# A change to a kernel

A Trainium2 kernel in raw Bass. Each change is traced through the code before it is run; then its result is given, and at the end why.

## The inputs

From the reference program:

~~~python
kernel_name = 'mk_adj_resnorm_d4_adj_r2_c228e2'
~~~

The reference program's inputs, by name, type and shape:

~~~text
x: float32 [4096, 64]
adj: int32 [4096, 4096]
L0_gnn_entity_embs: float32 [4096, 64]
L0_gnn_W: float32 [64, 64]
L0_gnn_a: float32 [128, 1]
L1_gnn_W: float32 [64, 64]
L1_gnn_a: float32 [128, 1]
L2_gnn_a: float32 [128, 1]
L3_gnn_a: float32 [128, 1]
~~~

## The kernel

This version passes the check below.

~~~python
from contextlib import ExitStack
import concourse.bass as bass
from concourse import mybir
ALU = mybir.AluOpType
ACT = mybir.ActivationFunctionType
AX = mybir.AxisListType
F32 = mybir.dt.float32
BF16 = mybir.dt.bfloat16
U8 = mybir.dt.uint8
I32 = mybir.dt.int32
RMAX = bass.bass_isa.ReduceOp.max
P = 128
SLOPE = (0.2, 0.2, 0.01, 0.2)
ELU, NONE, RELU = "elu", "none", "relu"
OUTPUT = (ELU, ELU, NONE, RELU)
EPS = 1e-5
TINY = 1e-38
MAGIC = float(0x5F3759DF)
def build(nc, x, adj, ent, W0, a0, W1, a1, a2, a3, out):
    N, F = x.shape
    NB = N // P
    SB = 4
    NS = NB // SB
    CW = SB * P
    F1 = F + 1
    RING = 4
    CHUNK = 1024
    NCH = N // CHUNK
    LAYERS = 4
    ctx = ExitStack()
    with ctx:
        def sb(name, shape, dt):
            return ctx.enter_context(nc.sbuf_tensor(name, shape, dt))
        def ps(name):
            return ctx.enter_context(nc.psum_tensor(name, [P, 512], F32))
        def sem(name):
            return ctx.enter_context(nc.semaphore(name))
        h = [sb("h0", [P, NB, F1], F32), sb("h1", [P, NB, F1], F32)]
        agg = sb("agg", [P, NB, F1], F32)
        tmp = sb("tmp", [P, NB, F1], F32)
        identf = sb("identf", [P, P], F32)
        identb = sb("identb", [P, P], BF16)
        onesf = sb("onesf", [P, P], F32)
        picks = sb("picks", [65, P], BF16)
        wmat = sb("wmat", [F, 2, F], F32)
        acol = sb("acol", [F, LAYERS, 2], F32)
        arep = sb("arep", [F, P], F32)
        wt = sb("wt", [F, 2, F], F32)
        wrow = sb("wrow", [P, LAYERS, 2, F], F32)
        E = sb("E", [F1, 2, F1], F32)
        colsum = sb("colsum", [F1, P], F32)
        meanrow = sb("meanrow", [P, F1], F32)
        scol = sb("scol", [P, NB], F32)
        dcol = sb("dcol", [P, NB], F32)
        ycol = sb("ycol", [P, NB], F32)
        st = sb("st", [P, 8, NB], F32)
        ext = sb("ext", [P, 4], F32)
        exta = sb("exta", [P, 4], F32)
        drow = sb("drow", [P, N], F32)
        nat = sb("nat", [P, 2, SB, N], BF16)
        junk = sb("junk", [P, CHUNK], BF16)
        rmax = sb("rmax", [P, SB, NCH], F32)
        sm = sb("sm", [P, 8, SB], F32)
        diag = sb("diag", [P, 2, SB, P], F32)
        xrow = sb("xrow", [P, CW], F32)
        s2hi = sb("s2hi", [65, CW], BF16)
        s2r = sb("s2r", [65, CW], F32)
        s2mid = sb("s2mid", [65, CW], BF16)
        s2rows = sb("s2rows", [65, CW], BF16)
        U = sb("U", [P, RING, CW], F32)
        stg = sb("stg", [P, 2, NB, CW], U8)
        numT = sb("numT", [F1, CW], F32)
        Wp = [ps(f"Wp{i}") for i in range(RING)]
        acc = ps("acc")
        rowp = [ps("rowp0"), ps("rowp1")]
        natp = ps("natp")
        maskT = nc.dram_tensor("maskT", [NB, P, N], U8, kind="Internal").ap()
        loaded = sem("loaded")
        consts = sem("consts")
        setup_pe = sem("setup_pe")
        setup_dve = sem("setup_dve")
        setup_act = sem("setup_act")
        hready = sem("hready")
        stored = [sem("stored0"), sem("stored1")]
        out_ready = sem("out_ready")
        adj_v = adj.rearrange("(p b) j -> b p j", b=NB)
        nat_j = nat[:, :, :, :].rearrange("p h k (j b) -> p h k b j", b=NB)
        drow_b = drow[:, :].rearrange("p (j b) -> p b j", b=NB)
        x_v = x.rearrange("(p b) f -> p b f", b=NB)
        ent_v = ent.rearrange("(p b) f -> p b f", b=NB)
        out_v = out.rearrange("(p b) f -> p b f", b=NB)
        mask_v = maskT.rearrange("b p i -> p b i")
        L = []
        for l in range(LAYERS):
            L.append({n: sem(f"{n}_{l}") for n in (
                "ext_ready", "ext_all", "diag_d", "drow_mm", "drow_ok", "cs_mm", "cs_ok", "mr_mm", "mr_ok",
                "landed0", "landed1", "landed2", "landed3", "landed4", "landed5", "landed6", "landed7",
                "binned", "diag_ok", "rows_mm", "rows_ev", "res_ok", "rows_ok", "turned", "saved",
                "w_full", "u_full", "p_full", "acc_full", "numt_ok", "nat_mm", "agg_ok",
                "elu_in", "elu_out", "layer")})
        block = ctx.enter_context(nc.Block())
        def src(l):
            return 1 if l == 0 else (l + 1) % 2
        def res(l):
            return 0 if l == 0 else (l + 1) % 2
        def dst(l):
            return 0 if l == 0 else l % 2
        @block.sync
        def _(sp):
            sp.dma_start(h[0][:, :, 0:F], x_v).then_inc(loaded, 16)
            sp.dma_start(h[1][:, :, 0:F], ent_v).then_inc(loaded, 16)
            sp.dma_start(wmat[:, 0, :], W0).then_inc(loaded, 16)
            sp.dma_start(wmat[:, 1, :], W1).then_inc(loaded, 16)
            for l, a in enumerate((a0, a1, a2, a3)):
                for t in range(2):
                    sp.dma_start(acol[:, l, t:t + 1], a[F * t:F * t + F, :]).then_inc(loaded, 16)
            for half in range(2):
                sp.sem_inc(stored[half], 16)
            for l in range(LAYERS):
                S = L[l]
                with sp.Fori(0, N - 2 * CW + 1, 2 * CW) as i0:
                    for half in range(2):
                        sp.wait_ge(S["saved"], i0 + (half + 1) * CW)
                        sp.dma_start(mask_v[:, :, bass.ds(i0 + half * CW, CW)], stg[:, half]).then_inc(
                            stored[half], 16)
            sp.wait_ge(L[LAYERS - 1]["layer"], 1)
            sp.dma_start(out_v, h[dst(LAYERS - 1)][:, :, 0:F]).then_inc(out_ready, 16)
            sp.wait_ge(out_ready, 16)
            for half in range(2):
                sp.wait_ge(stored[half], 16 + 16 * NS // 2 * LAYERS)
        @block.gpsimd
        def _(pool):
            nc.gpsimd.memset(identf[:], 0.0).then_inc(consts, 1)
            pool.wait_ge(consts, 1)
            nc.gpsimd.affine_select(out=identf[:], in_=identf[:], compare_op=ALU.not_equal, fill=1.0, base=0,
                                    pattern=[[-1, P]], channel_multiplier=1).then_inc(consts, 1)
            for l in range(LAYERS):
                S = L[l]
                def load(s, half):
                    for k in range(SB):
                        pool.dma_start(nat[:, half, k, :], adj_v[s * SB + k]).then_inc(
                            S[f"landed{half * SB + k}"], 16)
                if l:
                    pool.wait_ge(L[l - 1]["layer"], 1)
                load(0, 0)
                pool.wait_ge(S["ext_ready"], 1)
                nc.gpsimd.partition_all_reduce(exta[:, 0:2], ext[:, 0:2], P, RMAX).then_inc(S["ext_all"], 1)
                with pool.Fori(0, NS // 2) as J:
                    pool.wait_ge(S["turned"], J * 2 * NB + NB)
                    load(J * 2 + 1, 1)
                    pool.wait_ge(S["turned"], J * 2 * NB + 2 * NB)
                    load((J * 2 + 2) % NS, 0)
        @block.tensor
        def _(pe):
            pe.wait_ge(setup_dve, 1)
            for m in range(2):
                nc.tensor.matmul(rowp[0][0:F, F * m:F * m + F], wmat[:, m, :], identf[0:F, 0:F],
                                 start=True, stop=True).then_inc(setup_pe, 1)
            for l in range(LAYERS):
                for t in range(2):
                    n = 2 * l + t
                    pe.wait_ge(setup_dve, 2 + n)
                    rhs = wt[:, l, :] if l < 2 else identf[0:F, 0:F]
                    nc.tensor.matmul(rowp[1][:, 0:F], arep[:, :], rhs, start=True, stop=True).then_inc(setup_pe, 1)
            for l in range(LAYERS):
                S = L[l]
                V = h[src(l)]
                e = E[:, 1 if l == 1 else 0, :]
                pe.wait_ge(hready, l + 1)
                pe.sem_inc(S["turned"], NB)
                for b in range(NB):
                    mm = nc.tensor.matmul(natp[0:F1, 0:P], V[:, b, :], onesf[:, :], start=(b == 0), stop=(b == NB - 1))
                mm.then_inc(S["cs_mm"], 1)
                pe.wait_ge(S["cs_ok"], 1)
                nc.tensor.matmul(natp[:, 0:F1], colsum[:, :], e, start=True, stop=True).then_inc(S["mr_mm"], 1)
                for c in range(N // CW):
                    pe.wait_ge(S["diag_d"], c + 1)
                    if c >= 2:
                        pe.wait_ge(S["drow_ok"], c - 1)
                    nc.tensor.matmul(rowp[c % 2][:, :], onesf[:, :], diag[:, c % 2], start=True, stop=True).then_inc(
                        S["drow_mm"], 1)
                with pe.Fori(0, NS // 2) as J:
                    for half in range(2):
                        s = J * 2 + half
                        pe.wait_ge(S["diag_ok"], s + 1)
                        for q in range(2):
                            mm = nc.tensor.matmul(rowp[q][:, :], onesf[:, :], diag[:, q], start=True, stop=True)
                        mm.then_inc(S["rows_mm"], 1)
                        pe.wait_ge(S["binned"], s * SB + SB)
                        for t in range(NB + 3):
                            if t < NB:
                                for k in range(SB):
                                    mm = nc.tensor.matmul(Wp[t % RING][:, P * k:P * k + P], nat_j[:, half, k, t, :],
                                                          identb[:, :], start=(k == 0), stop=True,
                                                          skip_group_check=True)
                                mm.then_inc(S["turned"], 1)
                            if 0 <= t - 1 < NB:
                                if t == 1:
                                    pe.wait_ge(S["rows_ok"], s + 1)
                                pe.wait_ge(S["saved"], (s * NB + t) * (CW // NB))
                                nc.tensor.matmul(Wp[(t - 1) % RING][:, :], picks[:, :], s2rows[:, :], start=False,
                                                 stop=True, skip_group_check=True).then_inc(S["w_full"], 1)
                            if 0 <= t - 3 < NB:
                                b = t - 3
                                pe.wait_ge(S["p_full"], s * NB + b + 1)
                                mm = nc.tensor.matmul(acc[0:F1, :], V[:, b, :], U[:, b % RING, :], start=(b == 0),
                                                      stop=(b == NB - 1))
                        mm.then_inc(S["acc_full"], 1)
                        pe.wait_ge(S["numt_ok"], s + 1)
                        for k in range(SB):
                            mm = nc.tensor.matmul(natp[:, F1 * k:F1 * k + F1], numT[:, P * k:P * k + P], e,
                                                  start=True, stop=True)
                        mm.then_inc(S["nat_mm"], 1)
        @block.scalar
        def _(act):
            for l in range(LAYERS):
                S = L[l]
                act.wait_ge(S["cs_mm"], 1)
                nc.scalar.activation(colsum[:, :], natp[0:F1, 0:P], ACT.Copy).then_inc(S["cs_ok"], 1)
                act.wait_ge(S["mr_mm"], 1)
                nc.scalar.activation(meanrow[:, :], natp[:, 0:F1], ACT.Copy).then_inc(S["mr_ok"], 1)
                for c in range(N // CW):
                    act.wait_ge(S["drow_mm"], c + 1)
                    nc.scalar.activation(drow_b[:, SB * c:SB * c + SB, :],
                                         rowp[c % 2][:, :].rearrange("p (b j) -> p b j", b=SB), ACT.Copy).then_inc(
                        S["drow_ok"], 1)
                with act.Fori(0, NS // 2) as J:
                    for half in range(2):
                        s = J * 2 + half
                        act.wait_ge(stored[half], 16 * NS // 2 * l + 16 * J + 16)
                        act.wait_ge(S["rows_mm"], s + 1)
                        nc.scalar.activation(s2hi[:, :], rowp[0][0:65, :], ACT.Copy).then_inc(S["rows_ev"], 1)
                        nc.scalar.activation(s2rows[0:1, :], rowp[0][0:1, :], ACT.Copy).then_inc(S["rows_ev"], 1)
                        nc.scalar.activation(xrow[:, :], rowp[1][:, :], ACT.Copy).then_inc(S["rows_ev"], 1)
                        for t in range(NB + 2):
                            if t < NB:
                                act.wait_ge(S["turned"], s * NB + t + 1 + NB)
                                nc.scalar.activation(stg[:, half, t, :], Wp[t % RING][:, :], ACT.Relu,
                                                     bias=1.0).then_inc(S["saved"], CW // NB)
                            if t >= 2:
                                b = t - 2
                                act.wait_ge(S["u_full"], s * NB + b + 1)
                                nc.scalar.activation(U[:, b % RING, :], U[:, b % RING, :], ACT.Exp,
                                                     bias=dcol[:, b:b + 1]).then_inc(S["p_full"], 1)
                        act.wait_ge(S["acc_full"], s + 1)
                        nc.scalar.activation(numT[:, :], acc[0:F1, :], ACT.Copy).then_inc(S["numt_ok"], 1)
                        act.wait_ge(S["nat_mm"], s + 1)
                        nc.scalar.activation(agg[:, bass.ts(s, SB), :],
                                             natp[:, 0:SB * F1].rearrange("p (k f) -> p k f", k=SB),
                                             ACT.Copy).then_inc(S["agg_ok"], 1)
                if OUTPUT[l] == ELU:
                    act.wait_ge(S["elu_in"], 1)
                    nc.scalar.activation(tmp[:, :, 0:F], tmp[:, :, 0:F], ACT.Exp).then_inc(S["elu_out"], 1)
        @block.vector
        def _(dve):
            v = nc.vector
            def then_drain(_):
                dve.drain()
            def rows_of(col, n):
                return col.unsqueeze(2).to_broadcast([P, n, F])
            def scores(l):
                for t, (node, col) in enumerate(((h[res(l)], scol), (h[src(l)], dcol))):
                    v.tensor_tensor(tmp[:, :, 0:F], node[:, :, 0:F],
                                    wrow[:, l, t, :].unsqueeze(1).to_broadcast([P, NB, F]), ALU.mult)
                    dve.drain()
                    v.tensor_reduce(col[:, :], tmp[:, :, 0:F], AX.X, ALU.add)
                    dve.drain()
                v.tensor_scalar(ycol[:, :], dcol[:, :], -(1.0 - SLOPE[l]), None, ALU.mult)
                v.tensor_reduce(ext[:, 0:1], dcol[:, :], AX.X, ALU.max)
                v.tensor_reduce(ext[:, 1:2], dcol[:, :], AX.X, ALU.min, negate=True)
                dve.drain().then_inc(L[l]["ext_ready"], 1)
            v.memset(onesf[:], 1.0)
            v.memset(picks[:], 0.0)
            v.memset(s2rows[:], 0.0)
            for b in range(2):
                v.memset(h[b][:, :, F:F1], 1.0)
            dve.drain()
            for r in (0, 32, 64):
                v.memset(picks[r:r + 1, :], 1.0)
            dve.wait_ge(consts, 2)
            v.tensor_copy(identb[:], identf[:])
            dve.wait_ge(loaded, 16 * 12)
            for m in range(2):
                v.tensor_copy(E[:, m, :], identf[0:F1, 0:F1])
            dve.drain()
            v.tensor_copy(E[0:F, 1, 0:F], wmat[:, 1, :])
            dve.drain().then_inc(setup_dve, 1)
            dve.wait_ge(setup_pe, 2)
            v.tensor_copy(wt[:, :, :], rowp[0][0:F, 0:2 * F].rearrange("p (m f) -> p m f", m=2))
            for l in range(LAYERS):
                for t in range(2):
                    n = 2 * l + t
                    v.tensor_scalar(arep[:, :], onesf[0:F, :], acol[:, l, t:t + 1], None, ALU.mult)
                    dve.drain().then_inc(setup_dve, 1)
                    dve.wait_ge(setup_pe, 3 + n)
                    v.tensor_copy(wrow[:, l, t, :], rowp[1][:, 0:F])
                    dve.drain()
            scores(0)
            dve.drain().then_inc(hready, 1)
            for l in range(LAYERS):
                S = L[l]
                slope = SLOPE[l]
                for c in range(NB // SB):
                    if c >= 2:
                        dve.wait_ge(S["drow_mm"], c - 1)
                    v.tensor_tensor(diag[:, c % 2], identf[:, :].unsqueeze(1).to_broadcast([P, SB, P]),
                                    dcol[:, SB * c:SB * c + SB].unsqueeze(2).to_broadcast([P, SB, P]),
                                    ALU.mult).then_inc(S["diag_d"], 1)
                dve.wait_ge(S["ext_all"], 1)
                v.tensor_tensor(ext[:, 2:3], exta[:, 0:1], exta[:, 1:2], ALU.add)
                dve.drain()
                v.tensor_scalar(ext[:, 3:4], ext[:, 2:3], -2.0, -256.0, ALU.mult, ALU.add)
                v.tensor_scalar(exta[:, 2:3], exta[:, 1:2], -1.0, None, ALU.mult)
                dve.drain()
                dve.wait_ge(S["drow_ok"], N // CW)
                dve.wait_ge(S["drow_mm"], N // CW)
                def binarise(half, k, turn):
                    dve.wait_ge(S[f"landed{half * SB + k}"], turn)
                    v.tensor_scalar(nat[:, half, k, :], nat[:, half, k, :], 0.0, ext[:, 3:4], ALU.is_le, ALU.mult)
                    dve.drain().then_inc(S["binned"], 1)
                def row_max(half, k, c):
                    dve.drain()
                    v.tensor_tensor_reduce(junk[:, :], nat[:, half, k, CHUNK * c:CHUNK * c + CHUNK],
                                           drow[:, CHUNK * c:CHUNK * c + CHUNK], 1.0, -3.0e38, ALU.add, ALU.max,
                                           rmax[:, k, c:c + 1])
                def row_terms(s):
                    dve.drain()
                    v.tensor_reduce(sm[:, 0, :], rmax[:, :, :], AX.X, ALU.max)
                    dve.drain()
                    v.tensor_scalar(sm[:, 1, :], sm[:, 0, :], exta[:, 2:3], None, ALU.max)
                    dve.drain()
                    sc = scol[:, bass.ts(s, SB)]
                    v.tensor_tensor(sm[:, 2, :], sm[:, 1, :], sc, ALU.add)
                    dve.drain()
                    v.scalar_tensor_tensor(out=sm[:, 3, :], in0=sm[:, 2, :], scalar=slope, in1=sm[:, 2, :],
                                           op0=ALU.mult, op1=ALU.max)
                    dve.drain()
                    v.scalar_tensor_tensor(out=sm[:, 4, :], in0=sc, scalar=slope, in1=sm[:, 3, :],
                                           op0=ALU.mult, op1=ALU.subtract)
                    v.tensor_scalar(sm[:, 5, :], sc, 1.0 - slope, None, ALU.mult)
                    dve.drain()
                    v.tensor_tensor(diag[:, :, :, :].rearrange("p q k j -> p (q k) j"),
                                    identf[:, :].unsqueeze(1).to_broadcast([P, 2 * SB, P]),
                                    sm[:, 4:6, :].rearrange("p q k -> p (q k)").unsqueeze(2).to_broadcast(
                                        [P, 2 * SB, P]), ALU.mult).then_inc(S["diag_ok"], 1)
                for k in range(SB):
                    binarise(0, k, 16)
                    for c in range(NCH):
                        row_max(0, k, c)
                row_terms(0)
                with dve.Fori(0, NS // 2) as J:
                    for half in range(2):
                        s = J * 2 + half
                        dve.wait_ge(S["rows_ev"], 3 * s + 3)
                        v.tensor_tensor(s2r[:, :], rowp[0][0:65, :], s2hi[:, :], ALU.subtract)
                        dve.drain()
                        v.tensor_copy(s2mid[:, :], s2r[:, :])
                        dve.drain()
                        v.tensor_copy(s2rows[32:33, :], s2mid[32:33, :])
                        v.tensor_tensor(s2rows[64:65, :], s2r[64:65, :], s2mid[64:65, :], ALU.subtract)
                        dve.drain().then_inc(S["rows_ok"], 1)
                        for t in range(NB):
                            dve.wait_ge(S["w_full"], s * NB + t + 1)
                            v.scalar_tensor_tensor(out=U[:, t % RING, :], in0=xrow[:, :], scalar=ycol[:, t:t + 1],
                                                   in1=Wp[t % RING][:, :], op0=ALU.max,
                                                   op1=ALU.add).then_inc(S["u_full"], 1)
                            if t % 8 == 0:
                                binarise(1 - half, t // 8, 16 * J + (16 if half == 0 else 32))
                            if t % 2 == 1:
                                row_max(1 - half, t // 8, t % 8 // 2)
                        row_terms((s + 1) % NS)
                dve.wait_ge(S["agg_ok"], NS)
                dve.wait_ge(S["mr_ok"], 1)
                den = agg[:, :, F:F1].rearrange("p b o -> p (b o)")
                v.tensor_scalar(st[:, 0, :], den, 0.0, None, ALU.is_le)
                dve.drain()
                v.tensor_tensor(tmp[:, :, :], st[:, 0, :].unsqueeze(2).to_broadcast([P, NB, F1]),
                                meanrow[:, :].unsqueeze(1).to_broadcast([P, NB, F1]), ALU.mult)
                dve.drain()
                v.tensor_tensor(agg[:, :, :], agg[:, :, :], tmp[:, :, :], ALU.add)
                dve.drain()
                v.reciprocal(st[:, 1, :], den)
                dve.drain()
                A = agg[:, :, 0:F]
                Z = tmp[:, :, 0:F]
                H = h[res(l)][:, :, 0:F]
                v.tensor_tensor(A, A, rows_of(st[:, 1, :], NB), ALU.mult)
                dve.drain()
                if l == 0:
                    v.tensor_tensor(A, A, H, ALU.add)
                    dve.drain()
                if OUTPUT[l] == ELU:
                    v.tensor_scalar(Z, A, 0.0, None, ALU.min)
                    dve.drain().then_inc(S["elu_in"], 1)
                    dve.wait_ge(S["elu_out"], 1)
                    v.scalar_tensor_tensor(out=A, in0=A, scalar=0.0, in1=Z, op0=ALU.max, op1=ALU.add)
                    dve.drain()
                    v.scalar_tensor_tensor(out=A, in0=A, scalar=-1.0, in1=H, op0=ALU.add, op1=ALU.add)
                elif OUTPUT[l] == RELU:
                    v.scalar_tensor_tensor(out=A, in0=A, scalar=0.0, in1=H, op0=ALU.max, op1=ALU.add)
                else:
                    v.tensor_tensor(A, A, H, ALU.add)
                dve.drain()
                v.tensor_reduce(st[:, 2, :], A, AX.X, ALU.add)
                dve.drain()
                v.tensor_scalar(st[:, 3, :], st[:, 2, :], 1.0 / F, None, ALU.mult)
                dve.drain()
                v.tensor_tensor(A, A, rows_of(st[:, 3, :], NB), ALU.subtract)
                dve.drain()
                v.tensor_tensor(Z, A, A, ALU.mult)
                dve.drain()
                v.tensor_reduce(st[:, 4, :], Z, AX.X, ALU.add)
                dve.drain()
                v.tensor_scalar(st[:, 5, :], st[:, 4, :], 1.0 / F, EPS, ALU.mult, ALU.add)
                dve.drain()
                v.tensor_scalar(st[:, 6, :].bitcast(I32), st[:, 5, :].bitcast(I32), 1, None,
                                ALU.logical_shift_right)
                dve.drain()
                v.tensor_scalar(st[:, 7, :].bitcast(I32), st[:, 6, :].bitcast(I32), -1.0, MAGIC, ALU.mult, ALU.add)
                dve.drain()
                for _ in range(4):
                    v.tensor_tensor(st[:, 6, :], st[:, 7, :], st[:, 7, :], ALU.mult)
                    dve.drain()
                    v.scalar_tensor_tensor(out=st[:, 6, :], in0=st[:, 6, :], scalar=-0.5, in1=st[:, 5, :],
                                           op0=ALU.mult, op1=ALU.mult)
                    dve.drain()
                    v.scalar_tensor_tensor(out=st[:, 7, :], in0=st[:, 6, :], scalar=1.5, in1=st[:, 7, :],
                                           op0=ALU.add, op1=ALU.mult)
                    dve.drain()
                v.tensor_tensor(h[dst(l)][:, :, 0:F], A, rows_of(st[:, 7, :], NB), ALU.mult)
                dve.drain().then_inc(S["layer"], 1)
                if l + 1 < LAYERS:
                    scores(l + 1)
                    dve.drain().then_inc(hready, 1)
_INS = ["x", "adj", "L0_gnn_entity_embs", "L0_gnn_W", "L0_gnn_a", "L1_gnn_W", "L1_gnn_a", "L2_gnn_a", "L3_gnn_a"]
def kernel(**inputs):
    import numpy as _np
    import concourse.bacc as _bacc
    from concourse import mybir as _mybir
    from concourse.bass_utils import run_bass_kernel_spmd as _run
    nc = _bacc.Bacc("TRN2", target_bir_lowering=False, num_devices=1)
    arrays, args = {}, []
    for name in _INS:
        a = _np.ascontiguousarray(inputs[name])
        arrays[f"in_{name}_dram"] = a
        args.append(nc.dram_tensor(f"in_{name}_dram", a.shape, _mybir.dt.from_np(a.dtype), kind="ExternalInput").ap())
    shape = inputs["x"].shape
    res = nc.dram_tensor("out_dram", shape, _mybir.dt.float32, kind="ExternalOutput").ap()
    build(nc, *args, res)
    r = _run(nc, [arrays], core_ids=[0])
    return r.results[0]["out_dram"]
~~~

## The check

Each version is built for the chip and then run in the instruction-level simulator with its race detector on. The run must end, and the outputs must be finite and agree with the reference within bounds. A version can fail by a data race, a semaphore race, a deadlock, NaN or inf, wrong values, a read of memory that it has not written, or a refusal by the build. The simulator fills memory that was never written with NaN and refuses most reads of bytes that still belong to an earlier tile. The race detector takes semaphore waits and drains, with what follows from them, as order. Queue order serves between TensorE's matmuls and transposes, except in the row-tile case below; on another engine it does not order a compute instruction's write after an earlier compute instruction's read, whatever the distance. It also counts as data races, when nothing orders them, two engines on one PSUM bank and 32-partition quadrant, reads included; two matmuls from different row tiles of one tiling mode into one bank and quadrant; and two Pool instructions in which different Q7 cores both read or both write the same 16 partitions, the cores being counted from each operand's start partition. A wait on an engine's compute instruction covers its earlier compute instructions. Most reads of SBUF or PSUM bytes last written under another tensor's name are refused, padding included.

## Change 1, to the kernel above

~~~diff
--- before.py
+++ after.py
@@ -14,6 +14,8 @@
 ELU, NONE, RELU = "elu", "none", "relu"
 OUTPUT = (ELU, ELU, NONE, RELU)
 EPS = 1e-5
+ROWS_AT = (2, 4, 14, 22)
+FAST_RANGE = 60.0
 TINY = 1e-38
 MAGIC = float(0x5F3759DF)
 def build(nc, x, adj, ent, W0, a0, W1, a1, a2, a3, out):
@@ -27,6 +29,10 @@
     CHUNK = 1024
     NCH = N // CHUNK
     LAYERS = 4
+    HALF = N // 2
+    TR = 4
+    MR = 8
+    HB = NB // 2
     ctx = ExitStack()
     with ctx:
         def sb(name, shape, dt):
@@ -70,18 +76,27 @@
         U = sb("U", [P, RING, CW], F32)
         stg = sb("stg", [P, 2, NB, CW], U8)
         numT = sb("numT", [F1, CW], F32)
+        numF = sb("numF", [P, HALF], F32)
+        choice = sb("choice", [P, 1], I32)
+        qcol = sb("qcol", [P, NB], F32)
+        wcol = sb("wcol", [P, NB], F32)
+        rcol = sb("rcol", [P, NB], F32)
+        VW = sb("VW", [P, NB, F], F32)
+        MT = sb("MT", [F, 2 * F], F32)
+        EF = sb("EF", [P, 2, F1], F32)
+        T = nat[:, 0].rearrange("p k j -> p (k j)").bitcast(F32).rearrange("p (t i) -> p t i", t=TR)
+        mring = stg[:, 0].rearrange("p b i -> p (b i)").rearrange("p (t i) -> p t i", i=HALF)
         Wp = [ps(f"Wp{i}") for i in range(RING)]
         acc = ps("acc")
         rowp = [ps("rowp0"), ps("rowp1")]
         natp = ps("natp")
-        maskT = nc.dram_tensor("maskT", [NB, P, N], U8, kind="Internal").ap()
+        maskT = nc.dram_tensor("maskT", [P, NB * N], U8, kind="Internal").ap()
         loaded = sem("loaded")
         consts = sem("consts")
         setup_pe = sem("setup_pe")
         setup_dve = sem("setup_dve")
         setup_act = sem("setup_act")
         hready = sem("hready")
-        stored = [sem("stored0"), sem("stored1")]
         out_ready = sem("out_ready")
         adj_v = adj.rearrange("(p b) j -> b p j", b=NB)
         nat_j = nat[:, :, :, :].rearrange("p h k (j b) -> p h k b j", b=NB)
@@ -89,15 +104,17 @@
         x_v = x.rearrange("(p b) f -> p b f", b=NB)
         ent_v = ent.rearrange("(p b) f -> p b f", b=NB)
         out_v = out.rearrange("(p b) f -> p b f", b=NB)
-        mask_v = maskT.rearrange("b p i -> p b i")
-        L = []
-        for l in range(LAYERS):
-            L.append({n: sem(f"{n}_{l}") for n in (
-                "ext_ready", "ext_all", "diag_d", "drow_mm", "drow_ok", "cs_mm", "cs_ok", "mr_mm", "mr_ok",
-                "landed0", "landed1", "landed2", "landed3", "landed4", "landed5", "landed6", "landed7",
-                "binned", "diag_ok", "rows_mm", "rows_ev", "res_ok", "rows_ok", "turned", "saved",
-                "w_full", "u_full", "p_full", "acc_full", "numt_ok", "nat_mm", "agg_ok",
-                "elu_in", "elu_out", "layer")})
+        mask_v = maskT.rearrange("p (b i) -> p b i", b=NB)
+        first_path_sem = sem("paths")
+        path = {n: sem(n) for n in (
+            "diag_d", "drow_mm", "drow_ok", "cs_mm", "cs_ok", "mr_mm", "mr_ok",
+            "landed0", "landed1", "landed2", "landed3", "landed4", "landed5", "landed6", "landed7",
+            "binned", "diag_ok", "rows_mm", "rows_ev", "rows_ok", "turned", "saved", "stored0", "stored1",
+            "w_full", "u_full", "p_full", "acc_full", "numt_ok", "nat_mm", "agg_ok",
+            "f_in", "f_exp", "f_vw", "f_diag", "f_rmm", "f_row", "f_t", "f_pv", "f_num",
+            "f_nat") + tuple(f"f_mask{i}" for i in range(MR))}
+        L = [path | {n: sem(f"{n}_{l}") for n in (
+            "ext_ready", "ext_all", "choice", "elu_in", "elu_out", "layer", "left", "go")} for l in range(LAYERS)]
         block = ctx.enter_context(nc.Block())
         def src(l):
             return 1 if l == 0 else (l + 1) % 2
@@ -105,6 +122,17 @@
             return 0 if l == 0 else (l + 1) % 2
         def dst(l):
             return 0 if l == 0 else l % 2
+        def branch(eng, l, general, fast):
+            if l == 0:
+                general(l)
+                return
+            eng.wait_ge(L[l]["choice"], 1)
+            eng.wait_ge(L[l - 1]["go"], 1)
+            narrow = eng.value_load(choice[0:1, 0:1], min_val=0, max_val=1)
+            with eng.If(narrow):
+                fast(l)
+            with eng.Else():
+                general(l)
         @block.sync
         def _(sp):
             sp.dma_start(h[0][:, :, 0:F], x_v).then_inc(loaded, 16)
@@ -114,42 +142,66 @@
             for l, a in enumerate((a0, a1, a2, a3)):
                 for t in range(2):
                     sp.dma_start(acol[:, l, t:t + 1], a[F * t:F * t + F, :]).then_inc(loaded, 16)
-            for half in range(2):
-                sp.sem_inc(stored[half], 16)
-            for l in range(LAYERS):
-                S = L[l]
+            def general(l):
+                S = L[l]
+                for half in range(2):
+                    sp.sem_inc(S[f"stored{half}"], 16)
                 with sp.Fori(0, N - 2 * CW + 1, 2 * CW) as i0:
                     for half in range(2):
                         sp.wait_ge(S["saved"], i0 + (half + 1) * CW)
                         sp.dma_start(mask_v[:, :, bass.ds(i0 + half * CW, CW)], stg[:, half]).then_inc(
-                            stored[half], 16)
+                            S[f"stored{half}"], 16)
+                for half in range(2):
+                    sp.wait_ge(S[f"stored{half}"], 16 + 16 * NS // 2)
+            def fast(l):
+                S = L[l]
+                for half in range(2):
+                    with sp.Fori(0, NB * N - MR * N + 1, MR * N) as at:
+                        for u in range(MR):
+                            first = sp.compute_val(at + (u * N + HALF * half))
+                            sp.wait_ge(S["f_t"], at // N + half * NB + u + 1)
+                            sp.dma_start(mring[:, u], maskT[:, bass.ds(first, HALF)]).then_inc(
+                                S[f"f_mask{u}"], 16)
+            for l in range(LAYERS):
+                S = L[l]
+                branch(sp, l, general, fast)
+                sp.wait_ge(S["left"], 4)
+                for n in path.values():
+                    sp.sem_clear(n)
+                sp.drain().then_inc(S["go"], 1)
             sp.wait_ge(L[LAYERS - 1]["layer"], 1)
             sp.dma_start(out_v, h[dst(LAYERS - 1)][:, :, 0:F]).then_inc(out_ready, 16)
             sp.wait_ge(out_ready, 16)
-            for half in range(2):
-                sp.wait_ge(stored[half], 16 + 16 * NS // 2 * LAYERS)
         @block.gpsimd
         def _(pool):
             nc.gpsimd.memset(identf[:], 0.0).then_inc(consts, 1)
             pool.wait_ge(consts, 1)
             nc.gpsimd.affine_select(out=identf[:], in_=identf[:], compare_op=ALU.not_equal, fill=1.0, base=0,
                                     pattern=[[-1, P]], channel_multiplier=1).then_inc(consts, 1)
-            for l in range(LAYERS):
+            def general(l):
                 S = L[l]
                 def load(s, half):
                     for k in range(SB):
                         pool.dma_start(nat[:, half, k, :], adj_v[s * SB + k]).then_inc(
                             S[f"landed{half * SB + k}"], 16)
-                if l:
-                    pool.wait_ge(L[l - 1]["layer"], 1)
                 load(0, 0)
-                pool.wait_ge(S["ext_ready"], 1)
-                nc.gpsimd.partition_all_reduce(exta[:, 0:2], ext[:, 0:2], P, RMAX).then_inc(S["ext_all"], 1)
                 with pool.Fori(0, NS // 2) as J:
                     pool.wait_ge(S["turned"], J * 2 * NB + NB)
                     load(J * 2 + 1, 1)
                     pool.wait_ge(S["turned"], J * 2 * NB + 2 * NB)
                     load((J * 2 + 2) % NS, 0)
+            def fast(l):
+                S = L[l]
+                pool.wait_ge(S["f_exp"], 2)
+                nc.gpsimd.tensor_tensor(VW[:, :, 0:F - 1], h[src(l)][:, :, 0:F - 1],
+                                        wcol[:, :].unsqueeze(2).to_broadcast([P, NB, F - 1]),
+                                        ALU.mult).then_inc(S["f_vw"], 1)
+            for l in range(LAYERS):
+                S = L[l]
+                pool.wait_ge(S["ext_ready"], 1)
+                nc.gpsimd.partition_all_reduce(exta[:, 0:2], ext[:, 0:2], P, RMAX).then_inc(S["ext_all"], 1)
+                branch(pool, l, general, fast)
+                pool.drain().then_inc(S["left"], 1)
         @block.tensor
         def _(pe):
             pe.wait_ge(setup_dve, 1)
@@ -162,17 +214,69 @@
                     pe.wait_ge(setup_dve, 2 + n)
                     rhs = wt[:, l, :] if l < 2 else identf[0:F, 0:F]
                     nc.tensor.matmul(rowp[1][:, 0:F], arep[:, :], rhs, start=True, stop=True).then_inc(setup_pe, 1)
-            for l in range(LAYERS):
+            pe.wait_ge(setup_dve, 2 + 2 * LAYERS)
+            for m in range(2):
+                nc.tensor.matmul(rowp[0][:, F * m:F * m + F], MT[:, :], wmat[:, 1, :] if m else identf[0:F, 0:F],
+                                 start=True, stop=True).then_inc(setup_pe, 1)
+            def colsums(l):
                 S = L[l]
                 V = h[src(l)]
                 e = E[:, 1 if l == 1 else 0, :]
-                pe.wait_ge(hready, l + 1)
-                pe.sem_inc(S["turned"], NB)
                 for b in range(NB):
                     mm = nc.tensor.matmul(natp[0:F1, 0:P], V[:, b, :], onesf[:, :], start=(b == 0), stop=(b == NB - 1))
                 mm.then_inc(S["cs_mm"], 1)
                 pe.wait_ge(S["cs_ok"], 1)
                 nc.tensor.matmul(natp[:, 0:F1], colsum[:, :], e, start=True, stop=True).then_inc(S["mr_mm"], 1)
+            def fast(l):
+                S = L[l]
+                e = 1 if l == 1 else 0
+                def rows(c):
+                    pe.wait_ge(S["f_diag"], c + 1)
+                    if c >= 2:
+                        pe.wait_ge(S["f_row"], c - 1)
+                    nc.tensor.matmul(rowp[c % 2][:, :], onesf[:, :], diag[:, c % 2], start=True,
+                                     stop=True).then_inc(S["f_rmm"], 1)
+                def tile(half, b):
+                    n = half * NB + b
+                    pe.wait_ge(S["f_t"], MR + n + 1)
+                    for c in range(SB):
+                        a = F * (c % 2)
+                        mm = nc.tensor.matmul(Wp[2 * half + c // 2][a:a + F, :], VW[:, b, :],
+                                              T[:, n % TR, CW * c:CW * c + CW], start=(b == 0), stop=(b == NB - 1))
+                    mm.then_inc(S["f_pv"], 1)
+                def natural(half):
+                    pe.wait_ge(S["f_num"], 2 * half + 2)
+                    for c in range(SB):
+                        if c >= 2 or half:
+                            pe.wait_ge(S["f_nat"], SB * half + c - 1)
+                        a = F * (c % 2)
+                        for k in range(SB):
+                            at = CW * (c // 2) + P * k
+                            mm = nc.tensor.matmul((natp, acc)[c % 2][:, F1 * k:F1 * k + F1],
+                                                  numF[a:a + F, at:at + P], EF[a:a + F, e, :], start=True, stop=True)
+                        mm.then_inc(S["nat_mm"], 1)
+                for c in range(4):
+                    rows(c)
+                pe.wait_ge(S["f_vw"], 2)
+                pe.sem_inc(S["f_pv"], TR)
+                for b in range(NB):
+                    tile(0, b)
+                    if b in ROWS_AT:
+                        rows(SB + ROWS_AT.index(b))
+                    if b == 26:
+                        colsums(l)
+                for b in range(NB):
+                    tile(1, b)
+                    if b == 4:
+                        pe.wait_ge(S["mr_ok"], 1)
+                        natural(0)
+                natural(1)
+            def general(l):
+                S = L[l]
+                V = h[src(l)]
+                e = E[:, 1 if l == 1 else 0, :]
+                pe.sem_inc(S["turned"], NB)
+                colsums(l)
                 for c in range(N // CW):
                     pe.wait_ge(S["diag_d"], c + 1)
                     if c >= 2:
@@ -211,14 +315,49 @@
                             mm = nc.tensor.matmul(natp[:, F1 * k:F1 * k + F1], numT[:, P * k:P * k + P], e,
                                                   start=True, stop=True)
                         mm.then_inc(S["nat_mm"], 1)
+            for l in range(LAYERS):
+                pe.wait_ge(hready, l + 1)
+                branch(pe, l, general, fast)
+                pe.drain().then_inc(L[l]["left"], 1)
         @block.scalar
         def _(act):
-            for l in range(LAYERS):
+            def colsums(l):
                 S = L[l]
                 act.wait_ge(S["cs_mm"], 1)
                 nc.scalar.activation(colsum[:, :], natp[0:F1, 0:P], ACT.Copy).then_inc(S["cs_ok"], 1)
                 act.wait_ge(S["mr_mm"], 1)
                 nc.scalar.activation(meanrow[:, :], natp[:, 0:F1], ACT.Copy).then_inc(S["mr_ok"], 1)
+            def fast(l):
+                S = L[l]
+                act.wait_ge(S["f_in"], 1)
+                nc.scalar.activation(qcol[:, :], st[:, 0, :], ACT.Exp, scale=1.0 - SLOPE[l]).then_inc(S["f_exp"], 1)
+                nc.scalar.activation(wcol[:, :], st[:, 0, :], ACT.Exp, scale=SLOPE[l]).then_inc(S["f_exp"], 1)
+                nc.scalar.activation(rcol[:, :], st[:, 1, :], ACT.Exp, scale=SLOPE[l] - 1.0).then_inc(S["f_exp"], 1)
+                act.wait_ge(S["f_exp"], 2)
+                nc.scalar.activation(VW[:, :, F - 1:F], wcol[:, :].unsqueeze(2), ACT.Copy).then_inc(S["f_vw"], 1)
+                def rows(c):
+                    act.wait_ge(S["f_rmm"], c + 1)
+                    nc.scalar.activation(drow[:, CW * c:CW * c + CW], rowp[c % 2][:, :], ACT.Copy).then_inc(
+                        S["f_row"], 1)
+                for c in range(8):
+                    rows(c)
+                colsums(l)
+                for half in range(2):
+                    act.wait_ge(S["f_pv"], TR + NB * (half + 1))
+                    for b in range(2):
+                        nc.scalar.activation(numF[:, CW * b:CW * b + CW], Wp[2 * half + b][:, :],
+                                             ACT.Copy).then_inc(S["f_num"], 1)
+                    for c in range(SB):
+                        act.wait_ge(S["nat_mm"], SB * half + c + 1)
+                        s0 = SB * (SB * half + c)
+                        nc.scalar.activation(agg[:, s0:s0 + SB, :], (natp, acc)[c % 2][:, 0:SB * F1].rearrange(
+                            "p (k f) -> p k f", k=SB), ACT.Copy).then_inc(S["f_nat"], 1)
+                        if c == SB - 1:
+                            act.wait_ge(S["f_nat"], SB * half + SB)
+                act.sem_inc(S["agg_ok"], NS)
+            def general(l):
+                S = L[l]
+                colsums(l)
                 for c in range(N // CW):
                     act.wait_ge(S["drow_mm"], c + 1)
                     nc.scalar.activation(drow_b[:, SB * c:SB * c + SB, :],
@@ -227,7 +366,7 @@
                 with act.Fori(0, NS // 2) as J:
                     for half in range(2):
                         s = J * 2 + half
-                        act.wait_ge(stored[half], 16 * NS // 2 * l + 16 * J + 16)
+                        act.wait_ge(S[f"stored{half}"], 16 * J + 16)
                         act.wait_ge(S["rows_mm"], s + 1)
                         nc.scalar.activation(s2hi[:, :], rowp[0][0:65, :], ACT.Copy).then_inc(S["rows_ev"], 1)
                         nc.scalar.activation(s2rows[0:1, :], rowp[0][0:1, :], ACT.Copy).then_inc(S["rows_ev"], 1)
@@ -248,6 +387,10 @@
                         nc.scalar.activation(agg[:, bass.ts(s, SB), :],
                                              natp[:, 0:SB * F1].rearrange("p (k f) -> p k f", k=SB),
                                              ACT.Copy).then_inc(S["agg_ok"], 1)
+            for l in range(LAYERS):
+                S = L[l]
+                branch(act, l, general, fast)
+                act.drain().then_inc(S["left"], 1)
                 if OUTPUT[l] == ELU:
                     act.wait_ge(S["elu_in"], 1)
                     nc.scalar.activation(tmp[:, :, 0:F], tmp[:, :, 0:F], ACT.Exp).then_inc(S["elu_out"], 1)
@@ -295,9 +438,59 @@
                     dve.wait_ge(setup_pe, 3 + n)
                     v.tensor_copy(wrow[:, l, t, :], rowp[1][:, 0:F])
                     dve.drain()
+            last = identf[0:F, F - 1:F]
+            for q in range(2):
+                v.tensor_scalar(MT[:, F * q:F * q + F - 1], identf[0:F, 0:F - 1], last, None, ALU.subtract)
+                v.memset(MT[:, F * q + F - 1:F * q + F], 0.0)
+            dve.drain().then_inc(setup_dve, 1)
+            dve.wait_ge(setup_pe, 2 + 2 * LAYERS + 2)
+            v.tensor_copy(EF[:, :, 0:F], rowp[0][:, 0:2 * F].rearrange("p (m f) -> p m f", m=2))
+            for m in range(2):
+                v.tensor_tensor(EF[:, m, F:F1], identf[:, F - 1:F], identf[:, P - 1:P], ALU.add)
             scores(0)
             dve.drain().then_inc(hready, 1)
-            for l in range(LAYERS):
+            def bounds(l):
+                S = L[l]
+                dve.wait_ge(S["ext_all"], 1)
+                v.tensor_tensor(ext[:, 2:3], exta[:, 0:1], exta[:, 1:2], ALU.add)
+                dve.drain()
+                if l:
+                    v.tensor_scalar(choice[:, :], ext[:, 2:3], FAST_RANGE, None, ALU.is_le)
+                    dve.drain().then_inc(S["choice"], 1)
+            def fast(l):
+                S = L[l]
+                v.tensor_scalar(st[:, 0, :], dcol[:, :], exta[:, 0:1], None, ALU.subtract)
+                v.tensor_scalar(st[:, 1, :], scol[:, :], exta[:, 0:1], 0.0, ALU.add, ALU.max)
+                dve.drain().then_inc(S["f_in"], 1)
+                dve.wait_ge(S["f_exp"], 3)
+                def rows(c):
+                    if c >= 2:
+                        dve.wait_ge(S["f_rmm"], c - 1)
+                    v.tensor_tensor(diag[:, c % 2], identf[:, :].unsqueeze(1).to_broadcast([P, SB, P]),
+                                    rcol[:, SB * c:SB * c + SB].unsqueeze(2).to_broadcast([P, SB, P]),
+                                    ALU.mult).then_inc(S["f_diag"], 1)
+                def tiles(half, g0, g1):
+                    with dve.Fori(g0, g1) as g:
+                        for u in range(MR):
+                            n = half * NB + u
+                            dve.wait_ge(S[f"f_mask{u}"], g * 16 + 16 * (half * (NB // MR) + 1))
+                            dve.wait_ge(S["f_pv"], g * MR + n + 1)
+                            v.scalar_tensor_tensor(
+                                out=T[:, u % TR, :], in0=drow[:, HALF * half:HALF * half + HALF],
+                                scalar=qcol[:, bass.ds(g * MR + u, 1)], in1=mring[:, u, :],
+                                op0=ALU.max, op1=ALU.mult).then_inc(S["f_t"], 1)
+                dve.sem_inc(S["f_t"], MR)
+                for c in range(SB + 2):
+                    rows(c)
+                dve.wait_ge(S["f_row"], SB)
+                tiles(0, 0, 1)
+                rows(6)
+                tiles(0, 1, 2)
+                rows(7)
+                tiles(0, 2, NB // MR)
+                dve.wait_ge(S["f_row"], 2 * SB)
+                tiles(1, 0, NB // MR)
+            def general(l):
                 S = L[l]
                 slope = SLOPE[l]
                 for c in range(NB // SB):
@@ -306,9 +499,6 @@
                     v.tensor_tensor(diag[:, c % 2], identf[:, :].unsqueeze(1).to_broadcast([P, SB, P]),
                                     dcol[:, SB * c:SB * c + SB].unsqueeze(2).to_broadcast([P, SB, P]),
                                     ALU.mult).then_inc(S["diag_d"], 1)
-                dve.wait_ge(S["ext_all"], 1)
-                v.tensor_tensor(ext[:, 2:3], exta[:, 0:1], exta[:, 1:2], ALU.add)
-                dve.drain()
                 v.tensor_scalar(ext[:, 3:4], ext[:, 2:3], -2.0, -256.0, ALU.mult, ALU.add)
                 v.tensor_scalar(exta[:, 2:3], exta[:, 1:2], -1.0, None, ALU.mult)
                 dve.drain()
@@ -369,8 +559,13 @@
                             if t % 2 == 1:
                                 row_max(1 - half, t // 8, t % 8 // 2)
                         row_terms((s + 1) % NS)
+            for l in range(LAYERS):
+                S = L[l]
+                bounds(l)
+                branch(dve, l, general, fast)
                 dve.wait_ge(S["agg_ok"], NS)
                 dve.wait_ge(S["mr_ok"], 1)
+                dve.drain().then_inc(S["left"], 1)
                 den = agg[:, :, F:F1].rearrange("p b o -> p (b o)")
                 v.tensor_scalar(st[:, 0, :], den, 0.0, None, ALU.is_le)
                 dve.drain()
~~~

### Trace

1. Inventory of the hunks, in order.
 - Constants: ROWS_AT, FAST_RANGE, HALF=2048, TR=4, MR=8. The mask shapes give NB=32, N=4096, NS=8; outputs at partition `F * (c % 2)` give F=64.
 - New SBUF tensors: numF, choice, qcol, wcol, rcol, VW, MT, EF. Views: T on nat[:,0], mring on stg[:,0].
 - maskT becomes [P, NB*N]. The global `stored` pair goes.
 - Semaphores: one shared `path` set of 49, plus 8 per layer.
 - `branch`: layer 0 is always general; later layers read `choice`.
 - SP: per-layer stored, mask reads for fast, clears, `go`.
 - Pool: load(0,0) moves inside the branch; VW product added.
 - PE: two setup matmuls, fast path. ACT: exps, rows, numF, agg. DVE: MT/EF, bounds, tiles.

2. Space. Old tensors sum to 179596 bytes per partition. Added: 8192 (numF) + 8192 (VW) + 384 + 512 + 520 + 4 = 17804, about 197400. The Trainium skill puts usable space at about 208 KiB (212992), so it fits. T: 4*4096 bf16 is 32768 bytes, exactly 4x2048 fp32. mring: 32*512 = 16384 bytes, exactly 8x2048. Both are views of the same tensor, so no foreign name arises.

3. Shared semaphores. Can `sp.sem_clear(n)` meet a late increment? SP first waits `left` >= 4, one drain increment each from PE, ACT, Pool and DVE. Asynchronous sources are DMAs. landed0..3 receive 5 loads (80); DVE's last wait is 16*3+32 = 80. landed4..7 receive 64; the last wait is 64. stored ends at 16+64 = 80, and SP waits 80. f_mask ends at 128; DVE's last wait is 48+16*5 = 128. Every DMA is therefore seen before DVE's `left`. No path semaphore is used again before `eng.wait_ge(L[l - 1]["go"], 1)`, and `go` follows the clears and a drain.

4. DVE signals `left` before its epilogue, which still reads agg and meanrow. Could ACT in layer l+1 overwrite them? ACT also waits `choice` of l+1, incremented in `bounds(l+1)`, after the epilogue, scores and ext_all. That line orders it.

5. choice rewritten while someone still has to read it? DVE writes it again only after ext_all of the next layer (Pool has read it) and agg_ok (from ACT, which depends on PE). SP's read precedes the mask DMAs or stores that DVE or ACT awaited. It closes.

6. Setup. setup_dve gets 1+8+1 = 10; PE waits 2+8 = 10. setup_pe gets 2+8+2 = 12; DVE waits 12. rowp[0] was read into wt before the later DVE increments. MT is fully written (63 columns plus a zero, twice). EF columns 0..63 come from PSUM and column 64 from identf; `hready`'s drain covers them.

7. Does dropping V's column 63 give wrong values? VW's column 63 holds w, so feature 63 is absent. MT.T @ W gives W[f]-W[63] for f<63, and 0 in row 63. This is right if the features sum to zero. Fast runs only for l>=1, whose src is h[0], h[1], h[0], each last written by the mean-subtracting normalisation. The sum is zero up to rounding. EF's last column has ones at rows 63 and 127, giving the denominator.

8. Attention: w*max(q, r) with q = exp((1-slope)(d-dmax)), w = exp(slope(d-dmax)), r = exp((slope-1)*max(s+dmax,0)). For s+dmax>0 it equals exp(leaky(s+d)-(s+dmax)); otherwise it is proportional to exp(slope*d), with r=1>=q. Both normalise correctly. Range 60 leaves at least about 1e-26, above zero. Mask columns are in block order (s*512+k*128+p); fast drow is written in block order as well, unlike general's drow_b.

9. Mask ring. SP for tile n waits f_t >= n+1 with 8 credits, so tile n-8 is done. n=0 waits 1; n=8 waits 9; n=63 waits 64. DVE waits f_mask 16 at g=0, half 0 and 80 at g=0, half 1. T slot n%4: f_pv >= n+1 with 4 credits means tile n-4 was consumed. PE waits f_t 8+n+1.

10. Deadlock over rows? PE does rows 0..3; DVE emits rows 0..5, the last needing f_rmm >= 4. DVE then makes 8 tiles; tile 7 needs PE tile 3, which comes after rows(4) at b=2, whose diag exists. DVE rows(6) needs f_rmm 5, already possible. PE rows(5) after b=4 has f_diag 6. DVE rows(7), after tile 15, needs f_rmm 6. PE rows(6) at b=14 needs f_diag 7, supplied after tile 7; rows(7) at b=22 needs 8, supplied after tile 15. ACT finishes row 7, then colsums, while PE colsums sits at b=26. Half 1 needs f_row 8. No cycle.

11. PSUM. Tiles write Wp[2*half+c//2] at partitions 0-63 or 64-127, K=128. Two open groups share a bank but not a quadrant, and the skill's PSUM page makes such groups independent, since `start` clears only written quadrants. ACT reads Wp0/1 while PE writes Wp2/3.

12. natural: row tile 0 goes to natp, row tile 64 to acc, so different row tiles never share a bank. natp's earlier K=128 and K=65 matmuls are ended by `pe.wait_ge(S["mr_ok"], 1)`. f_nat waits: half 0, c=2 waits 1; c=3 waits 2; half 1, c=0 waits 3; c=3 waits 6. Each means the bank's previous copy is finished. numF is rewritten only after nat_mm 4. numF columns 0..1023 alone are read, and all are written.

13. VW: Pool writes columns 0..62, ACT column 63; f_vw >= 2 needs both. Both Pool operands are in SBUF. agg_ok is added only after f_nat 8. choice is I32 from a comparison, 0 or 1, within the stated limits.

14. Builder behaviour of If/Else, `at // N` and value_load is not in the printed lines. The riskiest new access is the reuse of shared semaphores across layers, whose clears are ordered by `left` >= 4 and `go`; next are the row-tile matmuls, closed by the two banks and mr_ok. No fault was found, so a pass is forecast.

Verdict before the run: it passes the check (chance of passing: 77 in 100).

### Result

The version passed the check.

## Why change 1 passed

A near version deadlocked:

~~~text
DeadlockException: Deadlock detected!
simulate(): machine quiescent with 16 timeline(s) still parked — deadlock:
  core 0 I-11991: parked on SemWait { wait: SyncWait { sync_type: semaphore, id: 146, ant_name: Some("f_pv"), wait_mode: sem_ge_reg, wait_value: None, wait_reg: Some("DVE_tmp_9261") }, receive_overhead_ns: 11 }
  core 0 I-187: parked on SemWait { wait: SyncWait { sync_type: semaphore, id: 145, ant_name: Some("f_t"), wait_mode: sem_ge_reg, wait_value: None, wait_reg: Some("SP_tmp_184") }, receive_overhead_ns: 0 }
[cut]
~~~

From that version to this one:

~~~diff
--- before.py
+++ after.py
@@ -15,4 +15,5 @@
 OUTPUT = (ELU, ELU, NONE, RELU)
 EPS = 1e-5
+ROWS_AT = (2, 4, 14, 22)
 FAST_RANGE = 60.0
 TINY = 1e-38
@@ -261,8 +262,7 @@
                 for b in range(NB):
                     tile(0, b)
-                    if b == 8:
-                        for c in range(4, 8):
-                            rows(c)
-                    if b == 12:
+                    if b in ROWS_AT:
+                        rows(SB + ROWS_AT.index(b))
+                    if b == 26:
                         colsums(l)
                 for b in range(NB):
@@ -470,6 +470,6 @@
                                     rcol[:, SB * c:SB * c + SB].unsqueeze(2).to_broadcast([P, SB, P]),
                                     ALU.mult).then_inc(S["f_diag"], 1)
-                def tiles(half):
-                    with dve.Fori(0, NB // MR) as g:
+                def tiles(half, g0, g1):
+                    with dve.Fori(g0, g1) as g:
                         for u in range(MR):
                             n = half * NB + u
@@ -481,14 +481,14 @@
                                 op0=ALU.max, op1=ALU.mult).then_inc(S["f_t"], 1)
                 dve.sem_inc(S["f_t"], MR)
-                for c in range(4):
+                for c in range(SB + 2):
                     rows(c)
-                for c in range(4, 6):
-                    rows(c)
-                dve.wait_ge(S["f_row"], 4)
-                tiles(0)
-                for c in range(6, 8):
-                    rows(c)
-                dve.wait_ge(S["f_row"], 8)
-                tiles(1)
+                dve.wait_ge(S["f_row"], SB)
+                tiles(0, 0, 1)
+                rows(6)
+                tiles(0, 1, 2)
+                rows(7)
+                tiles(0, 2, NB // MR)
+                dve.wait_ge(S["f_row"], 2 * SB)
+                tiles(1, 0, NB // MR)
             def general(l):
                 S = L[l]
~~~

The easiest place to break is the loop between PE's `rows(c)` calls, made inside its tile loop, and DVE's `rows`, made between tile groups. DVE makes tile n only at `f_pv` >= n+1, with 4 credits, so it runs at most 4 tiles ahead of PE.

In the near version, PE asked for rows 4 to 7 after `b == 8`, while DVE emitted rows 6 and 7 only after all 32 tiles of `tiles(0)`. After tile 8 PE has raised `f_pv` to 4+9 = 13; its `rows(6)` needs `f_diag` 7, but only 6 exist. DVE finishes tile 12 and parks on `f_pv` 14; `f_t` stands at 8+13 = 21 and SP parks on 22. The message shows the DVE wait on `f_pv` and the SP wait on `f_t`. The values are derived, and PE's park on `f_diag` is likely, since the list is cut.

Here `tiles(0, 0, 1)` then `rows(6)` supplies `f_diag` 7 after tile 7, and `tiles(0, 1, 2)` then `rows(7)` supplies 8 after tile 15. With `ROWS_AT = (2, 4, 14, 22)` PE asks for these after its tiles 14 and 22. The deciding rule comes from the code: its wait values and program order.

The trace in hindsight. The forecast was right. Step 10 decided it: it pairs each PE `rows` wait with the DVE diagonal that precedes the tiles PE needs, and its counts recompute correctly.

Step 3 is false in one sentence: "Every DMA is therefore seen before DVE's `left`". DVE never waits on `stored`. SP itself waits for 16+64 = 80 on each before it waits on `left`, so the clears remain safe.

Step 14 left the builder's handling of `If`, `at // N` and `value_load` open. The pass settles that the build accepts them and that the simulated run ends with right values; it settles nothing about the chip. Step 14 named semaphore reuse as riskiest, while the near run shows the interleaving of step 10 breaking.

To carry over. When one engine's production of an operand is interleaved with a credit-limited tile loop, check that each operand is issued before the last tile the producer can reach while the consumer waits for that operand.
